# Third layer's attention: the first head's left row spread over the partitions by TensorE into PSUM instead of by DMA, with the root weight load issued after the first row loads

A Trainium2 kernel in raw Bass, reviewed for correctness before it was run.

## The reference

~~~python
import numpy as np
import jax
import jax.numpy as jnp
def _softmax(x, axis=-1):
    return jax.nn.softmax(x, axis=axis)
def _gelu(x):
    return jax.nn.gelu(x, approximate=True)
def _silu(x):
    return jax.nn.silu(x)
def _sigmoid(x):
    return jax.nn.sigmoid(x)
def _layernorm(x, axis=-1, eps=1e-05):
    m = jnp.mean(x, axis=axis, keepdims=True)
    v = jnp.var(x, axis=axis, keepdims=True)
    return (x - m) / jnp.sqrt(v + eps)
def _scatter_add(tgt, idx, src, axis=0):
    return tgt.at[idx].add(src)
def _segment_sum(src, seg, n):
    return jax.ops.segment_sum(src, seg, n)
kernel_name = 'mk_gnn_resnorm_d4_gnn_r8_4827f5'
def setup_inputs(seed: int=0):
    np.random.seed(seed)
    _w = jnp.asarray
    def _rec_inputs():
        import jax
        import jax.numpy as jnp
        _gk = jax.random.key(seed)
        x = -0.0001126 + 1 * jax.random.normal(jax.random.fold_in(_gk, 1), (1250, 768), jnp.float32)
        src = jax.random.randint(jax.random.fold_in(_gk, 2), (20000,), 0, 1250, jnp.int32)
        dst = jax.random.randint(jax.random.fold_in(_gk, 3), (20000,), 0, 1250, jnp.int32)
        _o = jnp.argsort(dst, stable=True)
        src = src[_o]
        dst = dst[_o]
        edge_type_34 = jax.random.randint(jax.random.fold_in(_gk, 14), (20000,), 0, 34, jnp.int32)
        edge_weight1 = -0.00472126 + 0.997171 * jax.random.normal(jax.random.fold_in(_gk, 15), (20000, 1), jnp.float32)
        return (x, src, dst, edge_type_34, edge_weight1)
    x, src, dst, edge_type_34, edge_weight1 = _rec_inputs()
    def _L0_gnn_setup():
        import jax, jax.numpy as jnp
        import numpy as np
        N, E, D, H, C = (1250, 12500, 768, 4, 192)
        NEG_SLOPE = 0.2
        def gat_conv(x, src, dst, W, a_src, a_dst, b):
            h = (x @ W).reshape(N, H, C)
            as_n = (h * a_src).sum(-1)
            ad_n = (h * a_dst).sum(-1)
            e = jax.nn.leaky_relu(as_n[src] + ad_n[dst], NEG_SLOPE)
            m = jax.ops.segment_max(e, dst, num_segments=N)
            p = jnp.exp(e - m[dst])
            s = jax.ops.segment_sum(p, dst, num_segments=N)
            alpha = p / (s[dst] + 1e-16)
            out = jax.ops.segment_sum(alpha[:, :, None] * h[src], dst, num_segments=N)
            return out.reshape(N, H * C) + b
        key = jax.random.key(seed)
        ks = jax.random.split(key, 16)
        w = lambda k, shape: jax.random.normal(k, shape, dtype=jnp.float32) * 0.02
        inp = {}
        inp['x'] = jax.random.normal(ks[0], (N, D), dtype=jnp.float32)
        inp['edge_index'] = jax.random.randint(ks[1], (2, E), 0, N, dtype=jnp.int32)
        inp['batch'] = jnp.zeros((N,), dtype=jnp.int32)
        inp['edge_attr'] = jax.random.normal(ks[2], (E, 1), dtype=jnp.float32)
        inp['W_ah'] = w(ks[3], (D, D))
        inp['b_ah'] = jnp.zeros((D,), jnp.float32)
        for i in range(3):
            inp[f'W{i}'] = w(ks[4 + 3 * i], (D, H * C))
            inp[f'a_src{i}'] = w(ks[5 + 3 * i], (H, C))
            inp[f'a_dst{i}'] = w(ks[6 + 3 * i], (H, C))
            inp[f'b{i}'] = jnp.zeros((H * C,), jnp.float32)
        inp['W_out'] = w(ks[13], (3 * D, D))
        inp['b_out'] = jnp.zeros((D,), jnp.float32)
        return inp
    _L0_gnn_all = _L0_gnn_setup()
    _L0_gnn_in = {k: v for k, v in _L0_gnn_all.items() if k in ('W_ah', 'b_ah', 'W0', 'a_src0', 'a_dst0', 'b0', 'W1', 'a_src1', 'a_dst1', 'b1', 'W2', 'a_src2', 'a_dst2', 'b2', 'W_out', 'b_out')}
    del _L0_gnn_all
    def _L1_gnn_setup():
        import jax, jax.numpy as jnp
        import numpy as np
        N_NODES = 1250
        key = jax.random.key(seed)
        k1, k2, k3 = jax.random.split(key, 3)
        x = jax.random.normal(k1, (N_NODES, 768), dtype=jnp.float32)
        edge_index = jax.random.randint(k2, (2, 12500), 0, N_NODES, dtype=jnp.int32)
        W = jax.random.normal(k3, (768, 768), dtype=jnp.float32) * (1.0 / np.sqrt(768))
        b = jnp.zeros((768,), dtype=jnp.float32)
        return {'x': x, 'edge_index': edge_index, 'W': W, 'b': b}
    _L1_gnn_all = _L1_gnn_setup()
    _L1_gnn_in = {k: v for k, v in _L1_gnn_all.items() if k in ('W', 'b')}
    del _L1_gnn_all
    def _L2_gnn_setup():
        import jax, jax.numpy as jnp
        import numpy as np
        N = 2500
        DEG = 16
        E = N * DEG
        H = 12
        DIN = 64
        DOUT = 64
        NEG_SLOPE = 0.2
        key = jax.random.key(seed)
        k_h, k_src, k_w, k_al, k_ar, k_wr = jax.random.split(key, 6)
        std = 1.414 * np.sqrt(2.0 / (DIN + DOUT))
        h = jax.random.normal(k_h, (N, H * DIN), dtype=jnp.float32)
        src = jax.random.randint(k_src, (E,), 0, N, dtype=jnp.int64)
        dst = jnp.repeat(jnp.arange(N, dtype=jnp.int64), DEG)
        W = jax.random.normal(k_w, (DOUT, DIN), dtype=jnp.float32) * std
        attn_l = jax.random.normal(k_al, (1, H, DOUT), dtype=jnp.float32) * std
        attn_r = jax.random.normal(k_ar, (1, H, DOUT), dtype=jnp.float32) * std
        W_res = jax.random.normal(k_wr, (DOUT, DIN), dtype=jnp.float32) * std
        return {'h': h, 'src': src, 'dst': dst, 'W': W, 'attn_l': attn_l, 'attn_r': attn_r, 'W_res': W_res}
    _L2_gnn_all = _L2_gnn_setup()
    _L2_gnn_in = {k: v for k, v in _L2_gnn_all.items() if k in ('W', 'attn_l', 'attn_r', 'W_res')}
    del _L2_gnn_all
    def _L3_gnn_setup():
        import jax, jax.numpy as jnp
        import numpy as np
        N_NODES = 1250
        N_EDGES = 12500
        N_REL = 34
        DIM = 768
        def _graph_encoder(x, edge_index, edge_type, W_rel, W_root, b_rgcn, W_gcn, b_gcn):
            n = x.shape[0]
            src, dst = (edge_index[0], edge_index[1])
            ones = jnp.ones((src.shape[0],), dtype=x.dtype)
            seg = edge_type * n + dst
            agg = jax.ops.segment_sum(x[src], seg, num_segments=N_REL * n)
            cnt = jax.ops.segment_sum(ones, seg, num_segments=N_REL * n)
            mean = agg.reshape(N_REL, n, -1) / jnp.maximum(cnt, 1.0).reshape(N_REL, n, 1)
            h1 = jnp.einsum('rni,rio->no', mean, W_rel) + x @ W_root + b_rgcn
            xw = h1 @ W_gcn
            deg = jax.ops.segment_sum(ones, dst, num_segments=n) + 1.0
            dinv = jax.lax.rsqrt(deg)
            norm = dinv[src] * dinv[dst]
            out = jax.ops.segment_sum(xw[src] * norm[:, None], dst, num_segments=n)
            out = out + xw * (dinv * dinv)[:, None]
            return out + b_gcn
        key = jax.random.key(seed)
        ks = jax.random.split(key, 6)
        scale = 1.0 / np.sqrt(DIM)
        x = jax.random.normal(ks[0], (N_NODES, DIM), dtype=jnp.float32)
        edge_index = jax.random.randint(ks[1], (2, N_EDGES), 0, N_NODES, dtype=jnp.int32)
        edge_type = jax.random.randint(ks[2], (N_EDGES,), 0, N_REL, dtype=jnp.int32)
        W_rel = jax.random.normal(ks[3], (N_REL, DIM, DIM), dtype=jnp.float32) * scale
        W_root = jax.random.normal(ks[4], (DIM, DIM), dtype=jnp.float32) * scale
        b_rgcn = jnp.zeros((DIM,), dtype=jnp.float32)
        W_gcn = jax.random.normal(ks[5], (DIM, DIM), dtype=jnp.float32) * scale
        b_gcn = jnp.zeros((DIM,), dtype=jnp.float32)
        return {'x': x, 'edge_index': edge_index, 'edge_type': edge_type, 'W_rel': W_rel, 'W_root': W_root, 'b_rgcn': b_rgcn, 'W_gcn': W_gcn, 'b_gcn': b_gcn}
    _L3_gnn_all = _L3_gnn_setup()
    _L3_gnn_in = {k: v for k, v in _L3_gnn_all.items() if k in ('W_rel', 'W_root', 'b_rgcn', 'W_gcn', 'b_gcn')}
    del _L3_gnn_all
    return {'x': x, 'src': src, 'dst': dst, 'edge_type_34': edge_type_34, 'edge_weight1': edge_weight1, 'L0_gnn_W_ah': _L0_gnn_in['W_ah'], 'L0_gnn_b_ah': _L0_gnn_in['b_ah'], 'L0_gnn_W0': _L0_gnn_in['W0'], 'L0_gnn_a_src0': _L0_gnn_in['a_src0'], 'L0_gnn_a_dst0': _L0_gnn_in['a_dst0'], 'L0_gnn_b0': _L0_gnn_in['b0'], 'L0_gnn_W1': _L0_gnn_in['W1'], 'L0_gnn_a_src1': _L0_gnn_in['a_src1'], 'L0_gnn_a_dst1': _L0_gnn_in['a_dst1'], 'L0_gnn_b1': _L0_gnn_in['b1'], 'L0_gnn_W2': _L0_gnn_in['W2'], 'L0_gnn_a_src2': _L0_gnn_in['a_src2'], 'L0_gnn_a_dst2': _L0_gnn_in['a_dst2'], 'L0_gnn_b2': _L0_gnn_in['b2'], 'L0_gnn_W_out': _L0_gnn_in['W_out'], 'L0_gnn_b_out': _L0_gnn_in['b_out'], 'L1_gnn_W': _L1_gnn_in['W'], 'L1_gnn_b': _L1_gnn_in['b'], 'L2_gnn_W': _L2_gnn_in['W'], 'L2_gnn_attn_l': _L2_gnn_in['attn_l'], 'L2_gnn_attn_r': _L2_gnn_in['attn_r'], 'L2_gnn_W_res': _L2_gnn_in['W_res'], 'L3_gnn_W_rel': _L3_gnn_in['W_rel'], 'L3_gnn_W_root': _L3_gnn_in['W_root'], 'L3_gnn_b_rgcn': _L3_gnn_in['b_rgcn'], 'L3_gnn_W_gcn': _L3_gnn_in['W_gcn'], 'L3_gnn_b_gcn': _L3_gnn_in['b_gcn']}
def reference(x, src, dst, edge_type_34, edge_weight1, L0_gnn_W_ah, L0_gnn_b_ah, L0_gnn_W0, L0_gnn_a_src0, L0_gnn_a_dst0, L0_gnn_b0, L0_gnn_W1, L0_gnn_a_src1, L0_gnn_a_dst1, L0_gnn_b1, L0_gnn_W2, L0_gnn_a_src2, L0_gnn_a_dst2, L0_gnn_b2, L0_gnn_W_out, L0_gnn_b_out, L1_gnn_W, L1_gnn_b, L2_gnn_W, L2_gnn_attn_l, L2_gnn_attn_r, L2_gnn_W_res, L3_gnn_W_rel, L3_gnn_W_root, L3_gnn_b_rgcn, L3_gnn_W_gcn, L3_gnn_b_gcn):
    import jax
    import jax.numpy as jnp
    def _L0_gnn_ref(x, edge_index, batch, edge_attr, W_ah, b_ah, W0, a_src0, a_dst0, b0, W1, a_src1, a_dst1, b1, W2, a_src2, a_dst2, b2, W_out, b_out):
        import jax, jax.numpy as jnp
        import numpy as np
        N, E, D, H, C = (1250, 12500, 768, 4, 192)
        NEG_SLOPE = 0.2
        def gat_conv(x, src, dst, W, a_src, a_dst, b):
            h = (x @ W).reshape(N, H, C)
            as_n = (h * a_src).sum(-1)
            ad_n = (h * a_dst).sum(-1)
            e = jax.nn.leaky_relu(as_n[src] + ad_n[dst], NEG_SLOPE)
            m = jax.ops.segment_max(e, dst, num_segments=N)
            p = jnp.exp(e - m[dst])
            s = jax.ops.segment_sum(p, dst, num_segments=N)
            alpha = p / (s[dst] + 1e-16)
            out = jax.ops.segment_sum(alpha[:, :, None] * h[src], dst, num_segments=N)
            return out.reshape(N, H * C) + b
        loops = jnp.arange(N, dtype=edge_index.dtype)
        src = jnp.concatenate([edge_index[0], loops])
        dst = jnp.concatenate([edge_index[1], loops])
        x1 = jax.nn.relu(x @ W_ah + b_ah)
        xs = [jax.nn.relu(gat_conv(x1, src, dst, W, a_s, a_d, b)) for W, a_s, a_d, b in ((W0, a_src0, a_dst0, b0), (W1, a_src1, a_dst1, b1), (W2, a_src2, a_dst2, b2))]
        node_emb = jnp.concatenate(xs, axis=1)
        return jax.nn.relu(node_emb @ W_out + b_out)
    def _L1_gnn_ref(x, edge_index, W, b):
        import jax, jax.numpy as jnp
        import numpy as np
        N_NODES = 1250
        n = x.shape[0]
        loops = jnp.arange(n, dtype=edge_index.dtype)
        row = jnp.concatenate([edge_index[0], loops])
        col = jnp.concatenate([edge_index[1], loops])
        ones = jnp.ones(row.shape[0], dtype=x.dtype)
        deg = jax.ops.segment_sum(ones, col, num_segments=n)
        dinv = jnp.where(deg > 0, jax.lax.rsqrt(deg), 0.0)
        norm = dinv[row] * dinv[col]
        h = x @ W
        msg = h[row] * norm[:, None]
        out = jax.ops.segment_sum(msg, col, num_segments=n) + b
        return out
    def _L2_gnn_ref(h, src, dst, W, attn_l, attn_r, W_res):
        import jax, jax.numpy as jnp
        import numpy as np
        N = 2500
        DEG = 16
        E = N * DEG
        H = 12
        DIN = 64
        DOUT = 64
        NEG_SLOPE = 0.2
        n = h.shape[0]
        hv = h.reshape(n, H, DIN)
        ft = jnp.einsum('nhd,od->nho', hv, W)
        a1 = jnp.sum(ft * attn_l, axis=-1)
        a2 = jnp.sum(ft * attn_r, axis=-1)
        e = jax.nn.leaky_relu(a1[src] + a2[dst], negative_slope=NEG_SLOPE)
        m = jax.ops.segment_max(e, dst, num_segments=n)
        m = jnp.where(jnp.isfinite(m), m, 0.0)
        w = jnp.exp(e - m[dst])
        denom = jax.ops.segment_sum(w, dst, num_segments=n)
        alpha = w / jnp.maximum(denom[dst], 1e-16)
        msg = alpha[:, :, None] * ft[src]
        agg = jax.ops.segment_sum(msg, dst, num_segments=n)
        res = jnp.einsum('nhd,od->nho', hv, W_res)
        out = jax.nn.relu((agg + res).reshape(n, H * DOUT))
        return out
    def _L3_gnn_ref(x, edge_index, edge_type, W_rel, W_root, b_rgcn, W_gcn, b_gcn):
        import jax, jax.numpy as jnp
        import numpy as np
        N_NODES = 1250
        N_EDGES = 12500
        N_REL = 34
        DIM = 768
        def _graph_encoder(x, edge_index, edge_type, W_rel, W_root, b_rgcn, W_gcn, b_gcn):
            n = x.shape[0]
            src, dst = (edge_index[0], edge_index[1])
            ones = jnp.ones((src.shape[0],), dtype=x.dtype)
            seg = edge_type * n + dst
            agg = jax.ops.segment_sum(x[src], seg, num_segments=N_REL * n)
            cnt = jax.ops.segment_sum(ones, seg, num_segments=N_REL * n)
            mean = agg.reshape(N_REL, n, -1) / jnp.maximum(cnt, 1.0).reshape(N_REL, n, 1)
            h1 = jnp.einsum('rni,rio->no', mean, W_rel) + x @ W_root + b_rgcn
            xw = h1 @ W_gcn
            deg = jax.ops.segment_sum(ones, dst, num_segments=n) + 1.0
            dinv = jax.lax.rsqrt(deg)
            norm = dinv[src] * dinv[dst]
            out = jax.ops.segment_sum(xw[src] * norm[:, None], dst, num_segments=n)
            out = out + xw * (dinv * dinv)[:, None]
            return out + b_gcn
        return _graph_encoder(x, edge_index, edge_type, W_rel, W_root, b_rgcn, W_gcn, b_gcn)
    edge_index = jnp.stack([src, dst])
    batch0 = jnp.zeros((1250,), jnp.int32)
    x = _layernorm(x + _L0_gnn_ref(x, edge_index, batch0, edge_weight1, L0_gnn_W_ah, L0_gnn_b_ah, L0_gnn_W0, L0_gnn_a_src0, L0_gnn_a_dst0, L0_gnn_b0, L0_gnn_W1, L0_gnn_a_src1, L0_gnn_a_dst1, L0_gnn_b1, L0_gnn_W2, L0_gnn_a_src2, L0_gnn_a_dst2, L0_gnn_b2, L0_gnn_W_out, L0_gnn_b_out), axis=-1)
    x = _layernorm(x + _L1_gnn_ref(x, edge_index, L1_gnn_W, L1_gnn_b), axis=-1)
    x = _layernorm(x + _L2_gnn_ref(x, src, dst, L2_gnn_W, L2_gnn_attn_l, L2_gnn_attn_r, L2_gnn_W_res), axis=-1)
    x = _layernorm(x + _L3_gnn_ref(x, edge_index, edge_type_34, L3_gnn_W_rel, L3_gnn_W_root, L3_gnn_b_rgcn, L3_gnn_W_gcn, L3_gnn_b_gcn), axis=-1)
    return x
_drawn_inputs = setup_inputs
def setup_inputs(seed=0):
    import zlib
    import numpy as np
    out = dict(_drawn_inputs(seed))
    spreads = {'L0_gnn_b_ah': (0.0, 0.1),
     'L0_gnn_b0': (0.0, 0.1),
     'L0_gnn_b1': (0.0, 0.1),
     'L0_gnn_b2': (0.0, 0.1),
     'L0_gnn_b_out': (0.0, 0.1),
     'L1_gnn_b': (0.0, 0.1),
     'L3_gnn_b_rgcn': (0.0, 0.1),
     'L3_gnn_b_gcn': (0.0, 0.1)}
    factors = {'L0_gnn_a_src0': 64.0,
     'L0_gnn_a_dst0': 64.0,
     'L0_gnn_a_src1': 64.0,
     'L0_gnn_a_dst1': 64.0,
     'L0_gnn_a_src2': 64.0,
     'L0_gnn_a_dst2': 64.0}
    for name, (base, spread) in spreads.items():
        noise = np.random.default_rng([zlib.crc32(name.encode()), seed]).standard_normal(out[name].shape)
        drawn = base * np.exp(spread * noise) if base else spread * noise
        out[name] = jnp.asarray(drawn.astype(out[name].dtype))
    for name, factor in factors.items():
        out[name] = (out[name] * factor).astype(out[name].dtype)
    return out
~~~

## The kernel before

This version passed the check below.

Parts that the change does not touch are left out, as marked.

~~~python
from contextlib import ExitStack, contextmanager
import concourse.bass as bass
from concourse import mybir
F32 = mybir.dt.float32
F32R = mybir.dt.float32r
BF16 = mybir.dt.bfloat16
I32 = mybir.dt.int32
U16 = mybir.dt.uint16
ALU = mybir.AluOpType
ACT = mybir.ActivationFunctionType
AX = mybir.AxisListType.X
P = 128
N = 1250
NT = (N + P - 1) // P
NP = NT * P
D = 768
KC = D // P
HALF = D // 2
E = 20000
EP, ET = 125, 160
R = 34
RT = (E + R * (P - 1)) // P + 1
GT = 4
BG = (E + NT * (GT * P - 1)) // (GT * P)
BT = BG * GT
CW = NP + R
REC = 4
NONE = -1.0e30
SLOPE = 0.2
EPS_LN = 1e-5
TINY = 1e-16
WORK = 5 * KC * D
WAYS = 8
# ... lines 34 to 55 left out
def build(nc, a, out):
    ctx = ExitStack()
    with ctx:
        def sb(name, shape, dt=F32):
            return ctx.enter_context(nc.sbuf_tensor(name, shape, dt))
        def sem(name):
            return ctx.enter_context(nc.semaphore(name))
        def dram(name, shape, dt=F32):
            return nc.dram_tensor(name, shape, dt, kind="Internal").ap()
# ... lines 65 to 93 left out
        with nc.sbuf_tensor("mask1", [P, NT * NP], BF16) as mask1, nc.sbuf_tensor("work", [P, WORK], F32) as work, \
             nc.sbuf_tensor("hbuf", [P, NT * (D + 12)], F32) as hbuf:
            pass
        with nc.sbuf_tensor("xsplit7", [P, 8 * D], F32R) as xsplit7:
# ... lines 98 to 103 left out
        ps = ctx.enter_context(nc.psum_tensor("ps", [P, 8, 512], F32))
# ... lines 105 to 134 left out
        class Dense:
# ... lines 136 to 156 left out
            def weight(self, c):
                return self.w_at[c // KC][:, c % KC, :] if isinstance(self.w_at, list) else self.w_at[:, c, :]
            def load(self, sp, parts=None):
                for r in range(self.K) if parts is None else parts:
                    sp.dma_start(self.w_at[r] if isinstance(self.w_at, list) else self.w_at[:, r * KC:(r + 1) * KC, :],
# ... lines 162 to 184 left out
            def multiply(self, pe):
                K = self.K
# ... lines 187 to 189 left out
                pe.sem_inc(self.product, 2)
                pe.wait_ge(self.w_in, self.b[self.pick] + 16 * (K * self.pieces + (self.bias is not None)))
                def turn(i, u, r):
                    q = K * u + r
# ... lines 194 to 265 left out
            def multiply_single(self, pe, between):
# ... lines 267 to 286 left out
                turn(0)
                pe.wait_ge(self.w_in, self.b[self.pick] + 16 * (1 + (self.bias is not None)))
                for j in range(NT):
                    pe.wait_ge(self.taken, self.b["taken"] + j + 1)
# ... lines 291 to 343 left out
        class Norm:
# ... lines 345 to 363 left out
            VSTEPS = 5
# ... lines 365 to 397 left out
        W_AH = Dense("ah", [a["x"]], [a["L0_gnn_W_ah"]], w_slots[0], rows1, xt1, a["L0_gnn_b_ah"], brow1, single=True)
        W_H = [Dense(f"h{l}", [xa_d], [a[f"L0_gnn_W{l}"]], w_slots[(l + 1) % 2], rows1, xt1, single=(l == 2)) for l in range(3)]
        PREFIX = [(0, 0, R, 7, RT, RT), (1, R, NT, 7 + (GT - 1).bit_length(), BT, BG)]
# ... lines 401 to 462 left out
        WITH_TILE = 2
        def pe_phase1(pe):
            pe.wait_ge(s_const, 2)
            def offsets(j):
                if j == 1:
                    pe.wait_ge(s_rowsum, 1)
                    pe.matmul(ps[:, 4, HALF:HALF + R + NT], tri[0:EP, :], small[0:EP, 0:R + NT], start=True, stop=True)
                    pe.matmul(ps[:, 5, HALF:HALF + R + NT], ones[0:EP, :], small[0:EP, 0:R + NT], start=True, stop=True).then_inc(s_offs, 1)
            W_AH.multiply_single(pe, offsets)
            pe.wait_ge(s_offtaken, 1)
# ... lines 473 to 656 left out
        c3(4 * KC * D)
        turned_ps = [psf[:, 3 * 512 + u * NP:3 * 512 + (u + 1) * NP] for u in range(2)]
        crow = c3(2 * NP).rearrange("p (u n) -> p u n", u=2)
        deg = c3(NT)
# ... lines 661 to 668 left out
        def dve_phase3(v, step):
            step(v.tensor_scalar(inv, ct3[:, :, NP:CW], 1.0, None, ALU.max))
            step(v.reciprocal(inv, inv))
            v.sem_inc(s_inv, 1)
# ... lines 673 to 676 left out
        def dve_mask(v, step, j):
            row = crow[:, j % 2, :]
            v.wait_ge(s_row, j + 1)
            dg = row[:, j * P:(j + 1) * P]
            step(v.tensor_tensor(dg, dg, ident[:, :], ALU.add))
            v.sem_inc(s_crow, 1)
            step(v.tensor_scalar(mask1[:, j * NP:(j + 1) * NP], row, 0.0, NONE, ALU.is_equal, ALU.mult))
            v.sem_inc(s_rused, 1)
        def dve_mask2(v, step, j):
            c = ct[:, j * CW:j * CW + NP]
            step.count(v.tensor_scalar(c.bitcast(BF16), c, 0.0, NONE, ALU.is_equal, ALU.mult))
        def pe_phase3(pe):
            pe.sem_inc(s_cturn, 2)
            pe.wait_ge(s_cta, 2 + BG)
            att0.prime(pe)
            with pe.Fori(0, NT // 2) as i:
                for u in range(2):
# ... lines 694 to 696 left out
                    for k, s in enumerate((0, 1, 2, 3, 4, 5, 6, 7, 8, 9) if u == 0 else (2, 3, 4, 5, 6, 7, 8, 9, 0, 1)):
                        if k == 8:
                            pe.wait_ge(s_cout, j + 2)
                        last = pe.transpose(turned_ps[u][:, s * P:(s + 1) * P], crow[:, u, s * P:(s + 1) * P], ident[:, :])
                    last.then_inc(s_cturn, 1)
            pe.wait_ge(s_cout, 2 + NT)
        def act_phase3(act):
            def row(j, u):
                act.wait_ge(s_cturn, j + 1)
                act.wait_ge(s_rused, j + 1)
# ... lines 707 to 713 left out
            act.wait_ge(s_cta, 2 + BG)
            row(0, 0)
            act.wait_ge(s_deg, 1)
            act.activation(dinv[:, :], deg, ACT.Sqrt).then_inc(s_root, 1)
            with act.Fori(0, NT // 2 - 1) as i:
                for u in range(2):
                    row(2 * i + u + 1, 1 - u)
                    turned(2 * i + u, u)
            row(NT - 1, 1)
            turned(NT - 2, 0)
            turned(NT - 1, 1)
        def pe_lr_rows(pe, n):
            for k in range(2):
                last = pe.transpose(ps[0:12 * NT, 7, k * P:(k + 1) * P], lr[:, k * 12 * NT:(k + 1) * 12 * NT], ident[:, :])
            last.then_inc(att_sems[0][0], 1)
        def act_lr_rows(act, n, lrt):
            act.wait_ge(att_sems[0][0], n)
            act.activation(lrt[0:12 * NT, :], ps[0:12 * NT, 7, 0:2 * P], ACT.Copy).then_inc(att_sems[0][1], 1)
        def sp_lr_rows(sp, n, lrt):
            sp.wait_ge(att_sems[0][1], n)
            sp.dma_start(lrow_d.rearrange("(k p) n -> p k n", k=2), lrt[0:12 * NT, :].rearrange("p (k n) -> p k n", k=2))\
              .then_inc(att_sems[0][2], 16)
            sp.wait_ge(att_sems[0][2], 16 * n)
        att_sems = ([sem(f"att_{n}") for n in ("columns_turned", "columns_copied", "rows_stored")],
                    *([sem(f"att_{n}{u}") for u in range(k)] for n, k in (("l_row_in", 2), ("r_row_in", 2), ("shift_row_in", 2),
                                                                         ("features_in", 3), ("head_stored", 2))),
                    *(sem(f"att_{n}") for n in (
                        "columns_ready", "maxima_taken", "shift_ready", "shift_stored", "relu_ready", "shift_added", "exp_ready",
                        "weights_ready", "summed", "sums_free", "head_ready", "sums_copied", "turned_back", "banks_primed")))
        first_turned = [sem("att_first_shift_turned"), sem("att_first_shift_copied")]
        class Attention:
            H, CUTS = 12, [(0, 418), (418, 834), (834, N)]
            AHEAD = 4
            def __init__(self, turn, C, mask, columns, outs, isolated):
                self.turn = turn
                self.C, self.mask, self.columns, self.outs, self.isolated = C, mask, columns, outs, isolated
                self.narrow = C < P
                self.banks = 2 if self.narrow else 5
                self.b0 = 6 if self.narrow else 3
                self.tpb = NT // self.banks
                cv = Carve(work, WORK)
                if self.narrow:
                    cv(NT * D)
                self.Lb = [cv(N) for _ in range(2)]
                self.Rb = [cv(N)]
                self.lrt = cv(2 * P)
                self.Rb.append(cv(N))
                self.p = [cv(NP) for _ in range(3)]
                self.junk = cv(N)
                self.o = [cv(NT * C) for _ in range(2)]
                if self.narrow:
                    self.flat = cv(NP)[0:C + 1, :]
                    self.feat = lambda h, s: ft[:, s, h * (C + 1):(h + 1) * (C + 1)]
                else:
                    h5 = Carve(hbuf, NT * (D + 12))
                    self.slots = [h5(NT * (C + 1)).rearrange("p (j c) -> p j c", j=NT) for _ in range(3)]
                    self.feat = lambda h, s: self.slots[h % 3][:, s, :]
                self.l2, self.r4 = cv(24 * NT), cv(24 * NT)
                self.mh = [cv(NT) for _ in range(2)]
                self.y, self.z, self.M, self.c, self.den = (cv(NT) for _ in range(5))
                self.d = cv(NT)
                self.ones3 = cv(P, BF16, 3)
                self.ident = cv(P, BF16)
                self.turned = cv(P, BF16, 3 * NT)
                self.parts = [cv(3 * NT, BF16) for _ in range(2)]
                self.crow = [cv(NP, BF16, 3) for _ in range(2)]
                self.used = cv.at
                H, T = self.H, NT * self.H
                self.at = {"l_row": 8 * H, "r_row": 8 * H, "shift_row": 8 * H, "stored": 8 * H, "cols": 1, "max": T, "c": H, "c_out": 16 * H,
                           "relu": 3 * T, "add": 3 * T, "exp": 3 * T, "p": T, "agg": T, "free": 5 * H, "out": H}
                if not self.narrow:
                    self.at = {n: 0 for n in self.at}
                (self.rows, self.s_L, self.s_R, self.s_c_in, self.s_feat, self.s_stored, self.s_cols, self.s_max, self.s_c, self.s_c_out,
                 self.s_relu, self.s_add, self.s_exp, self.s_p, self.s_agg, self.s_free, self.s_out, self.s_flat, self.s_back,
                 self.s_primed) = att_sems
            def row(self, v):
                return lrow_d[v:v + NT, :].rearrange("j p -> (j p)")[0:N].partition_broadcast(P)
            def sp(self, sp, before=lambda: None):
                H = self.H
                def l_row(h):
                    if h >= 2:
                        sp.wait_ge(self.s_max, self.at["max"] + NT * (h - 1))
                    sp.dma_start(self.Lb[h % 2], self.row(self.columns[h][0])).then_inc(self.s_L[h % 2], 16)
                def r_row(h):
                    if h >= 2:
                        sp.wait_ge(self.s_relu, self.at["relu"] + 3 * NT * (h - 1))
                    sp.dma_start(self.Rb[h % 2], self.row(self.columns[h][1])).then_inc(self.s_R[h % 2], 16)
                def features(h, j0=0, j1=NT):
                    sp.dma_start(self.slots[h % 3][:, j0:j1, :],
                                 h_d[h // 4].rearrange("(j p) n -> p j n", p=P)[:, j0:j1, (h % 4) * 193:(h % 4 + 1) * 193])\
                      .then_inc(self.s_feat[h % 3], 16)
                def unit_done(q):
                    sp.wait_ge(self.s_agg, self.at["agg"] + (3 if self.narrow else 1) * (q + 1))
                def first_shift():
                    sp.wait_ge(first_turned[1], self.turn)
                    sp.dma_start(shift_d[0].rearrange("t (j p) -> (t j) p", p=P), self.turned).then_inc(self.s_c_out, 16)
                    sp.wait_ge(self.s_c_out, self.at["c_out"] + 16)
                    sp.dma_start(self.crow[0], shift_d[0]).then_inc(self.s_c_in[0], 16)
                def parts(h):
                    if not self.narrow:
                        return
                    if h:
                        sp.wait_ge(s_cols6, h)
                    for k, dram in enumerate((res_d, x2_d)):
                        sp.dma_start(parts6[:, k], dram.rearrange("(j p) n -> p j n", p=P)[:, :, h * 64:(h + 1) * 64]).then_inc(s_parts6, 16)
                def shift(h):
                    sp.wait_ge(self.s_c, self.at["c"] + h + 1)
                    sp.dma_start(shift_d[h].rearrange("t (j p) -> p t j", p=P), self.parts[h % 2].rearrange("p (t j) -> p t j", t=3),
                                 allow_slow_non_contiguous=True).then_inc(self.s_c_out, 16)
                    sp.wait_ge(self.s_c_out, self.at["c_out"] + 16 * (h + 1))
                    if h >= 2:
                        sp.wait_ge(self.s_add, self.at["add"] + 3 * NT * (h - 1))
                    sp.dma_start(self.crow[h % 2], shift_d[h]).then_inc(self.s_c_in[h % 2], 16)
                l_row(0)
                r_row(0)
                l_row(1)
                before()
                if not self.narrow:
                    for h in range(2):
                        for j in range(0, NT, 2):
                            features(h, j, j + 2)
                first_shift()
                l_row(2)
                shift(1)
                for h in range(H):
                    if h + 1 < H:
                        r_row(h + 1)
                    unit_done(NT * h + 1)
                    if h + 3 < H:
                        l_row(h + 3)
                    if h + 2 < H and not self.narrow:
                        for k in range(5):
                            unit_done(NT * h + 2 + k)
                            features(h + 2, 2 * k, 2 * k + 2)
                    parts(h)
                    if h + 2 < H:
                        shift(h + 2)
            def pool_rows(self, g, step):
                for h in range(self.H - 1):
                    g.wait_ge(self.s_out, self.at["out"] + h + 1)
                    self.columns_of_rows(g, step, h)
            def columns_of_rows(self, eng, step, h):
                o = self.o[h % 2].rearrange("p (j c) -> p j c", j=NT)
                eng.wait_ge(s_parts6, 32 * (h + 1))
                step(eng.tensor_tensor(o, o, parts6[:, 0], ALU.add))
                step(eng.tensor_scalar(o, o, 0.0, None, ALU.max))
                step(eng.tensor_tensor(z6[:, :, h * 64:(h + 1) * 64], o, parts6[:, 1], ALU.add))
                eng.sem_inc(s_cols6, 1)
            def pool(self, g, beside=lambda h: None):
                C = self.C
                for h in range(self.H):
                    beside(h)
                    g.wait_ge(self.s_out, self.at["out"] + h + 1)
                    dram, h0 = self.outs[h]
                    g.dma_start(dram.rearrange("(j p) n -> p j n", p=P)[:, :, h0 * C:(h0 + 1) * C],
                                self.o[h % 2].rearrange("p (j c) -> p j c", j=NT)).then_inc(self.s_stored[h % 2], 16)
                for u in range(2):
                    g.wait_ge(self.s_stored[u], self.at["stored"] + 16 * (self.H // 2))
            def dve(self, v, step, before=lambda j: None):
                H, C = self.H, self.C
                def maximum(t):
                    if t >= NT * H:
                        return
                    h, j = divmod(t, NT)
                    if j == 0:
                        v.wait_ge(self.s_L[h % 2], self.at["l_row"] + 16 * (h // 2 + 1))
                    if t:
                        v.wait_ge(self.s_max, self.at["max"] + t)
                    step.carry()
                    v.tensor_tensor_reduce(self.junk, self.mask[:, j, 0:N], self.Lb[h % 2], 1.0, NONE, ALU.add, ALU.max,
                                           self.mh[h % 2][:, j:j + 1]).then_inc(self.s_max, 1)
                    if j == NT - 1:
                        shifts(h)
                def shifts(h):
                    m, r0 = self.mh[h % 2], self.columns[h][1]
                    v.wait_ge(self.s_max, self.at["max"] + NT * (h + 1))
                    if self.isolated:
                        step(v.tensor_scalar(self.y, m, 0.1 * NONE, -NONE, ALU.is_lt, ALU.mult))
                        step(v.tensor_tensor(m, m, self.y, ALU.add))
                    step(v.tensor_tensor(self.z, m, lr[:, r0:r0 + NT], ALU.add))
                    step(v.scalar_tensor_tensor(self.M, self.z, SLOPE, self.z, ALU.mult, ALU.max))
                    step(v.scalar_tensor_tensor(self.c, self.M, -1.25, self.r4[:, r0:r0 + NT], ALU.mult, ALU.add))
                    if h >= 2:
                        v.wait_ge(self.s_c_out, self.at["c_out"] + 16 * (h - 1))
                    b = [self.parts[h % 2][:, k * NT:(k + 1) * NT] for k in range(3)]
                    step(v.tensor_copy(b[0], self.c))
                    step(v.tensor_tensor(self.d, self.c, b[0], ALU.subtract))
                    step(v.tensor_copy(b[1], self.d))
                    v.tensor_tensor(b[2], self.d, b[1], ALU.subtract).then_inc(self.s_c, 1)
                def weigh(q):
                    p = self.p[q % 3]
                    v.wait_ge(self.s_exp, self.at["exp"] + 3 * (q + 1))
                    v.scalar_tensor_tensor(p[:, 0:N], p[:, 0:N], 1.0, cnt3[:, q % NT, 0:N], ALU.min, ALU.mult).then_inc(self.s_p, 1)
                def evict(h):
                    if self.narrow:
                        v.wait_ge(self.s_back, h + 1)
                    else:
                        v.wait_ge(self.s_agg, self.at["agg"] + NT * (h + 1))
                    if h >= 2 and self.narrow:
                        v.wait_ge(s_cols6, h - 1)
                    elif h >= 2:
                        v.wait_ge(self.s_stored[h % 2], self.at["stored"] + 16 * (h // 2))
                    acc = ps[:, self.b0:self.b0 + self.banks, 0:self.tpb * (C + 1)].rearrange("p b (t c) -> p b t c", c=C + 1)
                    den = self.den.rearrange("p (b t) -> p b t", b=self.banks)
                    o = self.o[h % 2].rearrange("p (b t c) -> p b t c", b=self.banks, c=C)
                    step(v.tensor_scalar(den, acc[:, :, :, C], TINY, None, ALU.max if self.narrow else ALU.add))
                    step(v.reciprocal(self.den, self.den))
                    for b in range(self.banks):
                        ins = v.tensor_tensor(o[:, b], acc[:, b, :, 0:C], den[:, b].unsqueeze(2).to_broadcast([P, self.tpb, C]), ALU.mult)
                        ins.then_inc(self.s_free, 1)
                    v.wait_ge(self.s_free, self.at["free"] + self.banks * (h + 1))
                    v.sem_inc(self.s_out, 1)
                step.count(v.tensor_scalar(self.l2, lr[:, 0:24 * NT], SLOPE, None, ALU.mult))
                step.count(v.tensor_scalar(self.r4, lr[:, 0:24 * NT], 0.25, None, ALU.mult))
                for p in self.p:
                    step.count(v.memset(p[:, N:NP], 0.0))
                step.count(v.tensor_copy(self.ident, ident[:, :]))
                step(v.tensor_copy(self.ones3, ones[0:3, :]))
                v.sem_inc(self.s_cols, 1)
# ... lines 933 to 936 left out
                taken = NT + self.AHEAD
                late = 3 if self.narrow else 0
                for q in range(NT * H):
                    weigh(q)
# ... lines 941 to 943 left out
                    taken = upto
                    if q >= NT and q % NT == late:
                        evict(q // NT - 1)
                    if self.narrow and q >= 2 * NT and q % (2 * NT) == late + 4:
                        stats6(v, step, q // NT - 1)
                evict(H - 1)
                if self.narrow:
                    v.wait_ge(s_cols6, H - 1)
                    self.columns_of_rows(v, step, H - 1)
                    stats6(v, step, H - 1)
            def pe(self, pe):
                H, C = self.H, self.C
                def add(q):
                    if q >= NT * H:
                        return [lambda: None] * 3
                    h, s = divmod(q, NT)
                    def piece(b, c0, c1):
                        if s == 0 and b == 0:
                            pe.wait_ge(self.s_c_in[h % 2], self.at["shift_row"] + 16 * (h // 2 + 1))
                        pe.wait_ge(self.s_relu, self.at["relu"] + 3 * q + b + 1)
                        pe.matmul(ps[:, b, 0:c1 - c0], self.ones3, self.crow[h % 2][:, c0:c1], start=False, stop=True,
                                  skip_group_check=True).then_inc(self.s_add, 1)
                    return [lambda b=b, c0=c0, c1=c1: piece(b, c0, c1) for b, (c0, c1) in enumerate(self.CUTS)]
                def turn_back(h):
                    pe.wait_ge(self.s_flat, 3 * (h + 1))
                    if h:
                        pe.wait_ge(self.s_free, self.at["free"] + self.banks * h)
                    for dt in range(NT):
                        b, t = divmod(dt, self.tpb)
                        last = pe.transpose(ps[:, self.b0 + b, t * (C + 1):(t + 1) * (C + 1)], self.flat[:, dt * P:(dt + 1) * P],
                                            ident[0:C + 1, 0:C + 1])
                    last.then_inc(self.s_back, 1)
                def total(q):
                    h, s = divmod(q, NT)
                    adds = add(q + 2)
                    p = self.p[q % 3]
                    if s == 0 and not self.narrow:
                        pe.wait_ge(self.s_feat[h % 3], 16 * 5 * (h // 3 + 1))
                    pe.wait_ge(self.s_p, self.at["p"] + q + 1)
                    if self.narrow:
                        for k, n0 in enumerate(range(0, NP, 512)):
                            n1 = min(NP, n0 + 512)
                            if s == 0 and h:
                                pe.wait_ge(self.s_flat, 3 * (h - 1) + k + 1)
                            last = pe.matmul(ps[0:C + 1, 3 + k, 0:n1 - n0], self.feat(h, s), p[:, n0:n1], start=(s == 0), stop=(s == NT - 1))
                            last.then_inc(self.s_agg, 1)
                            adds[k]()
                        if s == 1 and h:
                            turn_back(h - 1)
                        return
                    for dt in range(NT):
                        b, t = divmod(dt, self.tpb)
                        if s == 0 and t == 0 and h:
                            pe.wait_ge(self.s_free, self.at["free"] + self.banks * (h - 1) + b + 1)
                        last = pe.matmul(ps[:, self.b0 + b, t * (C + 1):(t + 1) * (C + 1)], p[:, dt * P:(dt + 1) * P], self.feat(h, s),
                                         start=(s == 0 and t == 0), stop=(s == NT - 1), skip_group_check=True)
                        if dt == NT - 1:
                            last.then_inc(self.s_agg, 1)
                        if dt in (1, 4, 7):
                            adds[dt // 3]()
                pe.wait_ge(self.s_c, self.at["c"] + 1)
                pe.transpose(ps[0:3 * NT, 7, 448:512].bitcast(BF16), self.parts[0], self.ident).then_inc(first_turned[0], 1)
                for q in range(2):
                    for piece in add(q):
                        piece()
                for q in range(NT * H):
                    total(q)
                if self.narrow:
                    turn_back(H - 1)
            def prime(self, pe):
                for b in range(3):
                    pe.matmul(ps[:, b, :], ones[0:1, :], ident[0:1, :].unsqueeze(1).to_broadcast([1, 4, P]), start=True, stop=True)\
                      .then_inc(self.s_primed, 1)
            def act(self, act):
                H = self.H
                def relu(q, b):
                    if q >= NT * H:
                        return
                    h, s = divmod(q, NT)
                    c0, c1 = self.CUTS[b]
                    if s == 0 and b == 0:
                        act.wait_ge(self.s_R[h % 2], self.at["r_row"] + 16 * (h // 2 + 1))
                    col = self.columns[h][0] + s
                    if q:
                        act.wait_ge(self.s_exp, self.at["exp"] + 3 * (q - 1) + b + 1)
                    act.activation(ps[:, b, 0:c1 - c0], self.Rb[h % 2][:, c0:c1], ACT.Relu, bias=lr[:, col:col + 1]).then_inc(self.s_relu, 1)
                def exponent(q, b):
                    h, s = divmod(q, NT)
                    c0, c1 = self.CUTS[b]
                    col = self.columns[h][0] + s
                    if b == 0 and q >= 3:
                        act.wait_ge(self.s_agg, self.at["agg"] + (3 if self.narrow else 1) * (q - 2))
                    act.wait_ge(self.s_add, self.at["add"] + 3 * q + b + 1)
                    act.activation(self.p[q % 3][:, c0:c1], ps[:, b, 0:c1 - c0], ACT.Exp, bias=self.l2[:, col:col + 1], scale=1.0 - SLOPE)\
                       .then_inc(self.s_exp, 1)
                def sums_out(h, k):
                    if k == 0 and h:
                        act.wait_ge(self.s_back, h)
                    act.wait_ge(self.s_agg, self.at["agg"] + 3 * (NT * (h + 1) - 1) + k + 1)
                    n0, n1 = 512 * k, min(NP, 512 * (k + 1))
                    act.activation(self.flat[:, n0:n1], ps[0:self.C + 1, 3 + k, 0:n1 - n0], ACT.Copy).then_inc(self.s_flat, 1)
                act.wait_ge(self.s_primed, 6 if self.narrow else 3)
                act.wait_ge(self.s_cols, self.at["cols"] + 1)
                for b in range(3):
# ... lines 1048 to 1050 left out
                for q in range(NT * H):
                    turn = self.narrow and q >= NT and q % NT == 1
                    exponent(q, 0)
                    if turn:
# ... lines 1055 to 1063 left out
                    relu(q + 1, 2)
                if self.narrow:
                    for k in range(3):
                        sums_out(H - 1, k)
# ... lines 1068 to 1101 left out
        W_OUT = []
# ... lines 1103 to 1108 left out
        def sp_wout(sp):
            for l in range(3):
                sp.dma_start(colb[:, l * KC:(l + 1) * KC], a[f"L0_gnn_b{l}"].rearrange("(c p) -> p c", p=P),
                             allow_slow_non_contiguous=True).then_inc(s_colb, 16)
            for l in range(3):
                for j in range(NT):
                    W_OUT[l].stream_tile(sp, j, j % 2, P)
                    if l == 0 and j == 1:
                        for t in range(NT):
                            sp.dma_start(z4[:, t, :], a["L0_gnn_b_out"].partition_broadcast(P)).then_inc(s_b4, 16)
# ... lines 1119 to 1408 left out
        def dve_root(v, step):
# ... lines 1410 to 1422 left out
            for j in range(NT):
                v.wait_ge(W_ROOT.product, W_ROOT.b["product"] + j + 3)
                v.tensor_tensor(halves(hbuf[:, j * D:(j + 1) * D]), W_ROOT.psum(j % 2), halves(brow6), ALU.add).then_inc(W_ROOT.emptied, 1)
                c = j - 4
                if c == 0:
# ... lines 1428 to 1446 left out
        GW = XW = 4
# ... lines 1448 to 1452 left out
        W_ROOT = Dense("root", [x3_d], [a["L3_gnn_W_root"]], w6, None, xt7, resident=True)
# ... lines 1454 to 1503 left out
        def pe_rel(pe):
# ... lines 1505 to 1526 left out
            for k in range(2):
                turn(k, 1, k)
            pe.wait_ge(W_ROOT.emptied, W_ROOT.b["emptied"] + NT + 2)
            whole = (RT - 2) // GW
            with pe.Fori(0, whole) as i:
# ... lines 1532 to 1538 left out
        def act_rel(act, step):
            act_root(act)
            act.wait_ge(W_ROOT.product, W_ROOT.all_products)
            def take(k, u):
                act.wait_ge(s_turn7, k + 1)
# ... lines 1544 to 1579 left out
        UP = 4
# ... lines 1581 to 1597 left out
        def pe_sum(pe):
            def group(k, u, gathers):
                pe.wait_ge(s_sel8, k + 1)
                if not isinstance(k, int) or k >= 2:
                    pe.wait_ge(s_add8, k - 1)
                pe.wait_ge(s_g8[u], 16 * GT * gathers)
# ... lines 1604 to 1615 left out
        def dve_sum(v, step):
            v.tensor_copy(rows8, drec3[:, :, 3]).then_inc(s_idx8, 1)
            def select(k, u):
                if not isinstance(k, int) or k >= 2:
                    v.wait_ge(s_sum8, k - 1)
                v.tensor_tensor(sel8[:, GT * u:GT * (u + 1), :], iota[:, 0:P].unsqueeze(1).to_broadcast([P, GT, P]),
                                drec3[:, bass.ds(GT * k, GT), 1].unsqueeze(2).to_broadcast([P, GT, P]), ALU.is_equal).then_inc(s_sel8, 1)
            def add(k, u):
                b = v.value_load(group_dst[0:1, bass.ds(k, 1)], min_val=0, max_val=NT - 1)
# ... lines 1625 to 1640 left out
                    select(k + 2, k % 2)
        def sp_h1(sp):
            sp.dma_start(h1_d.rearrange("(j p) n -> p j n", p=P), hbuf[:, 0:NT * D].rearrange("p (j n) -> p j n", j=NT)).then_inc(s_h1, 16)
            sp.wait_ge(s_h1, 16)
        block = ctx.enter_context(nc.Block())
        @block.sync
        def _(sp):
            sp_phase1(sp)
            sp_lr_rows(sp, 1, att0.lrt)
            def counts_stored():
                sp.wait_ge(s_inv, 1)
                sp.dma_start(inv_d.rearrange("(j p r) c -> p j (r c)", p=P, r=R), inv).then_inc(s_invd, 16)
                sp.wait_ge(s_cta, 2 + BG)
                for u in range(2):
                    sp.wait_ge(s_h[u], 16 * (3 * NT // 2 + 1))
            att0.sp(sp, counts_stored)
            sp.wait_ge(s_invd, 16)
            for c in range(KC):
                W_OUT[0].load_piece(sp, c)
            meet(sp)
            sp_wout(sp)
            meet(sp)
            conv1.sp(sp)
            meet(sp)
            sp_heads(sp)
            meet(sp)
            sp_lr_rows(sp, 2, att2.lrt)
            W_ROOT.load(sp)
            att2.sp(sp)
            sp_rel(sp)
            meet(sp)
            conv3.dense.load(sp)
            meet(sp)
            sp_h1(sp)
            meet(sp)
            conv3.sp(sp)
            meet(sp)
        @block.tensor
        def _(pe):
            pe_phase1(pe)
            pe_phase3(pe)
            att0.pe(pe)
            meet(pe)
            for d in W_OUT:
                d.multiply(pe)
            meet(pe)
            conv1.pe(pe)
            meet(pe)
            pe_heads(pe)
            meet(pe)
            pe_lr_rows(pe, 2)
            att2.prime(pe)
            att2.pe(pe)
            pe_rel(pe)
            meet(pe)
            pe_sum(pe)
            meet(pe)
            meet(pe)
            conv3.pe(pe)
            meet(pe)
        @block.scalar
        def _(act):
            step = Steps(act, act_step)
            act_phase1(act, step)
            act_phase3(act)
            att0.act(act)
            meet(act)
            act_wout(act, step)
            meet(act)
            conv1.act(act, step)
            meet(act)
            act_heads(act, step)
            meet(act)
            act_lr_rows(act, 2, att2.lrt)
            att2.act(act)
            act_rel(act, step)
            meet(act)
            meet(act)
# ... lines 1719 to 1722 left out
        def _(v):
# ... lines 1724 to 1727 left out
            for u in range(2):
                v.wait_ge(s_h[u], 16 * (3 * NT // 2 + 1))
            att0.dve(v, step, lambda j: dve_mask(v, step, j))
            meet(v)
            dve_wout(v, step)
# ... lines 1733 to 1737 left out
            meet(v)
            att2.dve(v, step)
            v.sem_inc(W_ROOT.emptied, 2)
            v.sem_inc(s_split7, 1)
            dve_root(v, step)
# ... lines 1743 to 1751 left out
        def _(g):
            step = Steps(g, pool_step, pool_carrier)
            pool_phase1(g, step)
            g.wait_ge(s_invd, 16)
            att0.pool(g, lambda h: gather_inverses(g, 16 * h, min(RT, 16 * (h + 1))))
            g.wait_ge(s_invs, 16 * RT)
            meet(g)
# ... lines 1759 to 1763 left out
            meet(g)
            att2.pool_rows(g, step)
            pool_root(g, step)
            pool_rel(g, step)
# ... lines 1768 to 1773 left out
_OUTS = [((N, D), "float32")]
def kernel(**inputs):
# ... lines 1776 to 1781 left out
    for name, value in inputs.items():
# ... lines 1783 to 1788 left out
        args[name] = nc.dram_tensor(f"in_{name}", v.shape, _mybir.dt.from_np(v.dtype), kind="ExternalInput").ap()
    o = nc.dram_tensor("out_0", (N, D), _mybir.dt.float32, kind="ExternalOutput").ap()
# ... lines 1791 to 1794 left out
~~~

## The change

The narrow attention used to start by turning the `lr` columns, storing them to DRAM and loading head 0's left row back, broadcast to all partitions, before VectorE could take its first maxima. The change has TensorE build that row directly: ten matmuls with a broadcast `lr` column as the stationary operand and the identity as the moving one leave the row in PSUM banks 3 to 5. VectorE reads it there for head 0 and uses the loaded rows from head 1 on. The `W_ROOT` weight load moves behind the first two row DMAs, so that those are not queued after a large transfer.

~~~diff
--- before.py
+++ after.py
@@ -739,8 +739,9 @@
                                                                          ("features_in", 3), ("head_stored", 2))),
                     *(sem(f"att_{n}") for n in (
                         "columns_ready", "maxima_taken", "shift_ready", "shift_stored", "relu_ready", "shift_added", "exp_ready",
                         "weights_ready", "summed", "sums_free", "head_ready", "sums_copied", "turned_back", "banks_primed")))
+        first_spread = sem("att_first_l_row_spread")
         first_turned = [sem("att_first_shift_turned"), sem("att_first_shift_copied")]
         class Attention:
             H, CUTS = 12, [(0, 418), (418, 834), (834, N)]
             AHEAD = 4
@@ -823,9 +824,10 @@
                     sp.wait_ge(self.s_c_out, self.at["c_out"] + 16 * (h + 1))
                     if h >= 2:
                         sp.wait_ge(self.s_add, self.at["add"] + 3 * NT * (h - 1))
                     sp.dma_start(self.crow[h % 2], shift_d[h]).then_inc(self.s_c_in[h % 2], 16)
-                l_row(0)
+                if not self.narrow:
+                    l_row(0)
                 r_row(0)
                 l_row(1)
                 before()
                 if not self.narrow:
@@ -874,14 +876,18 @@
                 def maximum(t):
                     if t >= NT * H:
                         return
                     h, j = divmod(t, NT)
-                    if j == 0:
-                        v.wait_ge(self.s_L[h % 2], self.at["l_row"] + 16 * (h // 2 + 1))
+                    row = self.Lb[h % 2]
+                    if t < NT and self.narrow:
+                        v.wait_ge(first_spread, 1)
+                        row = psf[:, 3 * 512:3 * 512 + N]
+                    elif j == 0:
+                        v.wait_ge(self.s_L[h % 2], self.at["l_row"] + 16 * (h // 2 + 1 - (self.narrow and h % 2 == 0)))
                     if t:
                         v.wait_ge(self.s_max, self.at["max"] + t)
                     step.carry()
-                    v.tensor_tensor_reduce(self.junk, self.mask[:, j, 0:N], self.Lb[h % 2], 1.0, NONE, ALU.add, ALU.max,
+                    v.tensor_tensor_reduce(self.junk, self.mask[:, j, 0:N], row, 1.0, NONE, ALU.add, ALU.max,
                                            self.mh[h % 2][:, j:j + 1]).then_inc(self.s_max, 1)
                     if j == NT - 1:
                         shifts(h)
                 def shifts(h):
@@ -1009,8 +1015,14 @@
                 for q in range(NT * H):
                     total(q)
                 if self.narrow:
                     turn_back(H - 1)
+            def spread_first(self, pe):
+                c0 = self.columns[0][0]
+                for j in range(NT):
+                    last = pe.matmul(psf[:, 3 * 512 + j * P:3 * 512 + (j + 1) * P], lr[:, c0 + j:c0 + j + 1].to_broadcast([P, P]), ident[:, :],
+                                     start=True, stop=True)
+                last.then_inc(first_spread, 1)
             def prime(self, pe):
                 for b in range(3):
                     pe.matmul(ps[:, b, :], ones[0:1, :], ident[0:1, :].unsqueeze(1).to_broadcast([1, 4, P]), start=True, stop=True)\
                       .then_inc(self.s_primed, 1)
@@ -1664,10 +1676,9 @@
             meet(sp)
             sp_heads(sp)
             meet(sp)
             sp_lr_rows(sp, 2, att2.lrt)
-            W_ROOT.load(sp)
-            att2.sp(sp)
+            att2.sp(sp, lambda: W_ROOT.load(sp))
             sp_rel(sp)
             meet(sp)
             conv3.dense.load(sp)
             meet(sp)
@@ -1687,8 +1698,9 @@
             conv1.pe(pe)
             meet(pe)
             pe_heads(pe)
             meet(pe)
+            att2.spread_first(pe)
             pe_lr_rows(pe, 2)
             att2.prime(pe)
             att2.pe(pe)
             pe_rel(pe)
~~~

## The check

The check is the build for the chip, then a run in the instruction-level simulator with its race detector on. The run must end, and the outputs must be finite and agree with the reference within bounds. The ways it can end:

A. it passes
B. a data race: two accesses to the same memory (SBUF, PSUM or DRAM) that nothing orders, a PSUM bank conflict among them
C. a semaphore race: a wait that different increments can meet, or an increment or clear that is not ordered with a wait and can change what the wait sees
D. deadlock or hang: instructions wait on each other for ever, whether the build finds the cycle, the simulator stops, or the run times out
E. NaN or inf turns up in an output or on the way
F. wrong values: finite, but they differ from the reference by more than the check allows
G. a read of memory that was never written or still holds another tile's data, or an access out of bounds
H. the build refuses the kernel: no space, an operand or instruction that the hardware rules do not allow, or a check of the builder such as low-precision accumulation
I. the chip stops the program with an error

## The review, before the run

**PSUM banks 3 to 5, the place of most risk.**
- `spread_first` writes `psf[:, 3 * 512 + j * P : ...]` for j = 0..9, columns 1536 to 2815. Tiles 0–3 fall in bank 3, 4–7 in bank 4, 8–9 in bank 5, and none crosses a bank.
- The read covers 1250 of the 1280 written columns, so nothing unwritten is read.
- VectorE waits `first_spread >= 1`, raised by the last matmul. Matmuls complete in order, and `pe_lr_rows` already relies on a single increment on the last instruction.

**The next writer of those banks.**
- This is `total(0)`, into `ps[0:C + 1, 3 + k, ...]`. Before it, `att2.pe` waits `s_c >= at["c"] + 1`.
- That increment ends `shifts(0)`, which first waits `s_max >= at["max"] + NT`. All ten reads have therefore completed before TensorE writes there again. `s_p` gives the same order a second time.
- Meanwhile TensorE touches only bank 7 (`pe_lr_rows`, the first turn) and banks 0–2 (`prime`, `add`). ScalarE touches bank 7 and then banks 0–2. No second engine enters banks 3–5 during the reads.

**The earlier users of banks 3 to 5.** These are in the heads phase, before `meet(pe)`. The barrier is not shown. `prime` and `pe_lr_rows` already write banks 0–2 and 7 straight after it, and `lr` is read at the same point, so the barrier already carries this kind of dependency.

**Repeated `start=True` in one bank.** As the Trainium skill's PSUM page states, `first_mm` clears written-bits over the bank and not data. Each group is one closed matmul on disjoint columns, so nothing later accumulates onto a cleared bit. The paired transposes in bank 7 have the same shape.

**Values and layout.**
- `out[m, n] = sum_k lr[k, c0 + j] * ident[k, n] = lr[n, c0 + j]`, the same on every output partition. Column `j*P + n` is node `j*P + n`, the order that `self.row` gave through `lrow_d`.
- A NaN in a pad row of `lr` would spread through the matmul. However, `lr[:, col]` is already the bias for all 128 partitions, and its results pass through `p` into sums, so the pads must already be finite.
- A rounding error in the maximum would only move the softmax shift, with `p` capped at 1.0.

**Operands.**
- `tensor_tensor_reduce` has one PSUM input and one SBUF input, within VectorE's limit. A read across banks already occurs in `evict`.
- The stationary operand has step 0 along its columns. No visible line does this. Partitions still come from dim 0, and no stated rule forbids a zero step.
- `lr` and `ident` already meet in a TensorE transpose, so their dtypes agree.

**Semaphore counts on `s_L`.**
- `att0` leaves each of the two at 6 × 16 = 96, which is `8 * H`.
- In `att2`, `s_L[0]` now gets heads 2, 4, 6, 8, 10. Head 2 waits 96 + 16·(1 + 1 − 1) = 112 and head 10 waits 96 + 80 = 176; both match the loads.
- `s_L[1]` keeps its old formula: head 1 waits 112.
- `l_row(4)` waits for the maxima of heads 0 to 2, so two loads never share one wait. For `att0` the subtracted flag is False.

**Buffers.** `Lb[0]` is first written by `l_row(2)`, which still waits for head 0's maxima. `Lb[0]` has no reader for head 0 now. The loads of `Lb[1]`, `Rb[0]` and `Rb[1]` are unchanged.

**`W_ROOT.load`.** `before()` is called outside the `not self.narrow` test, so the load is still issued once. It comes after `r_row(0)` and `l_row(1)` and before `first_shift`, and its consumer still waits on its own semaphore. A later write to `w6` adds no hazard.

**Deadlock.** `spread_first` waits for nothing after the barrier. VectorE needs only it for head 0, and `pe_lr_rows` follows unconditionally.

**Least trust:** the zero-step stationary operand at build, then the barrier's cover of earlier reads of banks 3–5.

Chances: A 0.86, B 0.04, C 0.01, D 0.02, E 0.01, F 0.02, G 0.01, H 0.03, I 0.00.

Forecast: A.

## The result

The version failed with a data race.

~~~text
PsumBankConflict: PSUM bank conflict (core 0): PE WRITE(ps) and the earlier Activation READ(ps) both use PSUM bank 7, partitions 0-31, and nothing orders them: the earlier instruction is Activation instruction #1266 and engine PE is only synchronized with Activation instructions through #1265. Two engines may not access one 2048-byte PSUM bank within the same 32-partition quadrant at the same time, reads included and whether or not their bytes overlap (here partitions 0-119 on Activation and 0-29 on PE): the bank is one single-ported RAM per partition and the hardware does not arbitrate. On trn2 the NEFF runs to completion and NRT reports TRAINIUM_NC_ERROR_TYPE_PSUM_COLLISION (NRT_EXEC_COMPLETED_WITH_ERR, code 1004), a colliding read can return corrupted data and a colliding Activation or DVE write is mostly dropped; measured for every pairing of a PE write, an Activation read or write and a DVE read or write in one block, clean across quadrants and across banks. Order the two with a semaphore wait, or put them on different banks. (neuron-cc's scheduler fences such pairs, in a pass concourse does not run; Tile serializes the accesses to each PSUM bank.)
Prior Instruction I-11322 : ACT Activation wait:S[att_columns_turned]>=2 out=[dt.float32@work_set+11430:[[23040, 120], [1, 256]]] in=[dt.float32@ps_set+3584:[[4096, 120], [1, 256]], 0, 1, 0] func=ActivationFunctionType.Copy  update:S[att_columns_copied]++1
Current Instruction I-5322 :  PE Matmult wait:S[att_shift_ready]>=13 out=[dt.bfloat16@ps_set+8064:[[8192, 30], [1, 128]]] in=[dt.bfloat16@work_set+42420:[[46080, 128], [1, 128]], dt.bfloat16@work_set+42676:[[46080, 128], [1, 30]]] start_tensor_calc=True stop_tensor_calc=True is_transpose=True tile_size=(128, 32) tile_position=(0, 0)  update:S[att_first_shift_turned]++1
~~~

## The repair

A later version passed the same check. Against the failing version:

~~~diff
--- before.py
+++ after.py
@@ -1002,18 +1002,19 @@
                         if s == 0 and t == 0 and h:
                             pe.wait_ge(self.s_free, self.at["free"] + self.banks * (h - 1) + b + 1)
                         last = pe.matmul(ps[:, self.b0 + b, t * (C + 1):(t + 1) * (C + 1)], p[:, dt * P:(dt + 1) * P], self.feat(h, s),
                                          start=(s == 0 and t == 0), stop=(s == NT - 1), skip_group_check=True)
                         if dt == NT - 1:
                             last.then_inc(self.s_agg, 1)
                         if dt in (1, 4, 7):
                             adds[dt // 3]()
                 pe.wait_ge(self.s_c, self.at["c"] + 1)
+                pe.wait_ge(self.rows[1], self.turn)
                 pe.transpose(ps[0:3 * NT, 7, 448:512].bitcast(BF16), self.parts[0], self.ident).then_inc(first_turned[0], 1)
                 for q in range(2):
                     for piece in add(q):
                         piece()
                 for q in range(NT * H):
                     total(q)
                 if self.narrow:
                     turn_back(H - 1)
             def spread_first(self, pe):
~~~

## Why

**The two accesses.** The tool names a ScalarE read and a TensorE write in bank 7.

The earlier one is the copy in `act_lr_rows`: `act.activation(lrt[0:12 * NT, :], ps[0:12 * NT, 7, 0:2 * P], ACT.Copy)`. It covers 120 partitions and 256 columns from `ps_set+3584`, and 3584 = 7 · 512. Its wait, `S[att_columns_turned]>=2`, is the call with `n` = 2.

The later one is `pe.transpose(ps[0:3 * NT, 7, 448:512].bitcast(BF16), ...)` in `att2.pe`. It covers 30 partitions from bf16 element 8064, which is fp32 element 4032 = 3584 + 448. Its wait, `S[att_shift_ready]>=13`, is `self.at["c"] + 1` with `at["c"]` = `H` = 12.

The bytes are disjoint, columns 0–255 against 448–511. The bank and the first quadrant are shared, and that is what the tool objects to.

**What ordered them before.** No wait in TensorE's code names the copy. The order came through head 0's row:

1. The copy increments `att_sems[0][1]`.
2. `sp_lr_rows` waits for it, stores `lrow_d` and waits for the store.
3. `l_row(0)` loads the row and raises `s_L[0]`.
4. VectorE waits `s_L` in `maximum(0)`, takes ten maxima, and `shifts(0)` raises `s_c`.
5. TensorE waits `s_c` and transposes into bank 7.

**What the change cut.** For `t < NT and self.narrow`, VectorE now waits only `first_spread`. TensorE raises that in `spread_first`, before `pe_lr_rows` has even written the columns that ScalarE copies. The chain to `s_c` becomes TensorE, VectorE, TensorE, and ScalarE is not in it.

Head 1's row still comes after the copy, through `l_row(1)`. But `shifts(0)` runs at `j == NT - 1` of head 0, before VectorE waits for that row. So `s_c` reaching 13 says nothing of the copy. The tool says the same: TensorE is synchronized with ScalarE "through #1265", and the copy is "#1266".

`att0` keeps `l_row(0)` and with it the old chain.

**The repair.** It adds one line before the transpose: `pe.wait_ge(self.rows[1], self.turn)`. `self.rows` is `att_sems[0]`, so `rows[1]` is the semaphore that the copy itself increments on completion. The later version passed, so the direct wait replaces the lost order. It is a cure: TensorE now starts the write only after the read is done.

It should not close a cycle. The copy waits only for `pe_lr_rows`, which precedes `att2.pe` in TensorE's code. For `att0` the wait repeats an order that already existed. The repair touches nothing else; the `s_L` counts, the spread matmuls and the moved `W_ROOT.load` stand as they were.

**Not settled.** The constructor calls that set `self.turn` are left out. The value 2 for `att2` is inferred from `act_lr_rows(act, 2, ...)` and from the pass. The report concerns missing order; it does not show that the two instructions overlapped in time.

## On a chip

It could do harm: the Trainium skill's page "PSUM — Partial Sum Buffer" says that a TensorE write and a ScalarE read in one bank and quadrant at the same time, even on disjoint columns, raise `PSUM_COLLISION`, end the run with status 1004 and can corrupt the read, here the rows bound for `lrow_d`. It needs actual overlap, though. By the code the copy can start as soon as the two transposes end, while the write follows ten maxima on VectorE and the shift steps, so overlap looks unlikely unless ScalarE is late; nothing shown measures this.

## The review in hindsight

The review had the two parties in adjoining sentences and passed over them: "Meanwhile TensorE touches only bank 7 (`pe_lr_rows`, the first turn) and banks 0–2 (`prime`, `add`). ScalarE touches bank 7 and then banks 0–2. No second engine enters banks 3–5 during the reads." There it asked only whether banks 3 to 5, the new buffer, were safe. Bank 7 appears there for both engines, and what orders them was not asked.

The fact that breaks the order is also in the review, under deadlock: "VectorE needs only it for head 0". That was used to show progress. Read the other way, it says that head 0's `s_c` no longer depends on ScalarE's copy.

The check that would have found it was open in the printed lines. The diff replaces the wait on `s_L` for head 0 of the narrow attention. Following that wait back gives `l_row(0)`, then `sp_lr_rows`, then `sp.wait_ge(att_sems[0][1], n)`, which is the copy out of bank 7. Following it forward gives `s_c` and the transpose into bank 7. No other wait in `att2.pe` ahead of that transpose names ScalarE.

The findings on the `s_L` counts, on the values and on the zero-step stationary operand agree with the later pass, which kept those lines.

## What to carry to other kernels

When a change removes a wait or feeds a consumer by a shorter path, list everything the old path ordered, not only the data it carried. Follow the removed semaphore back to each engine on the chain and forward to each later access, read or write, and look for a pair that now has no order of its own. In PSUM make that list by bank and 32-partition quadrant, since disjoint columns of one bank still conflict. Where one engine reuses a bank that another reads, a direct wait on the reader's own completion semaphore does not depend on how other data travels.
